# A change to a kernel

A Trainium2 kernel in raw Bass. Each change is traced through the code before it is run; then its result is given, and at the end why.

## The inputs

From the reference program:

~~~python
kernel_name = 'mk_gnn_preln_d4_gnn_r32_41ba97'
~~~

The reference program's inputs, by name, type and shape:

~~~text
x: float32 [3125, 128]
src: int32 [103125]
dst: int32 [103125]
edge_attr_64: float32 [103125, 64]
edge_type_100: int32 [103125]
L0_gnn_msg_w1: float32 [192, 128]
L0_gnn_msg_b1: float32 [128]
L0_gnn_msg_w2: float32 [128, 128]
L0_gnn_msg_b2: float32 [128]
L0_gnn_upd_w1: float32 [256, 128]
L0_gnn_upd_b1: float32 [128]
L0_gnn_upd_w2: float32 [128, 128]
L0_gnn_upd_b2: float32 [128]
L1_gnn_W: float32 [128, 128]
L1_gnn_attn: float32 [256]
L1_gnn_rel_emb: float32 [100, 1]
L2_gnn_W: float32 [128, 128]
L2_gnn_b: float32 [128]
L3_gnn_W_self: float32 [128, 128]
L3_gnn_b_self: float32 [128]
L3_gnn_W_neigh: float32 [128, 128]
L3_gnn_b_neigh: float32 [128]
~~~

## The kernel

This version passes the check below. Parts that the changes do not touch are left out, as marked.

~~~python
from contextlib import ExitStack
import concourse.bass as bass
from concourse import mybir
F32 = mybir.dt.float32
F16 = mybir.dt.float16
BF16 = mybir.dt.bfloat16
I32 = mybir.dt.int32
ALU = mybir.AluOpType
ACT = mybir.ActivationFunctionType
AX = mybir.AxisListType
ds = bass.ds
P = 128
D = 128
N = 3125
NT = -(-N // P)
NP = NT * P
# ... lines 17 to 38 left out
BANK = 512
CUTS = [(a, min(a + BANK, NP)) for a in range(0, NP, BANK)]
# ... lines 41 to 47 left out
class Chain:
    def __init__(self, eng, sem, count=None):
        self.eng, self.sem, self.value = eng, sem, [0] if count is None else count
    def __call__(self, ins):
        ins.then_inc(self.sem, 1)
        self.value[0] += 1
        self.eng.wait_ge(self.sem, self.value[0])
def build(nc, x, src, dst, ea, et, w1, b1, w2, b2, u1, c1, u2, c2,
# ... lines 56 to 60 left out
    with ExitStack() as top:
        def tsb(name, shape, dt=F32):
            return top.enter_context(nc.sbuf_tensor(name, shape, dt))
        def sem(name):
            return top.enter_context(nc.semaphore(name))
        X = tsb("X", [P, NT, D])
        H = tsb("H", [P, NT, D])
        HT = tsb("HT", [P, NP])
        ident = tsb("ident", [P, P])
        iota128 = tsb("iota128", [P, P])
        stats = tsb("stats", [P, NT, 6])
        mv = tsb("mv", [P, NT, 2])
        rstd = tsb("rstd", [P, NT])
        nbias = tsb("nbias", [P, NT])
        eps = tsb("eps", [P, 1])
        ones = tsb("ones", [P, P])
# ... lines 77 to 80 left out
        S = tsb("S", [P, NT + 1, D + 1])
        wl = {}
# ... lines 83 to 91 left out
        mid = ExitStack()
        def msb(name, shape, dt=F32):
            return mid.enter_context(nc.sbuf_tensor(name, shape, dt))
        tilei = msb("tilei", [1, 3, TT], I32)
        keep = msb("keep", [P, TT])
        PN = msb("PN", [P, NT + 1, 3, D], BF16)
        s_ln = {name: sem("ln_" + name) for name in ("stats", "root", "h", "turned", "copied", "chain")}
# ... lines 99 to 146 stand in the diff
            lo = sb("lo", [P, 2, EC])
            tile = sb("tile", [P, 2, EC])
            binf = sb("binf", [P, EC])
# ... lines 150 to 163 left out
            with ExitStack() as ctx:
# ... lines 165 to 168 left out
                def fb(name, shape, dt=F32):
                    return ctx.enter_context(nc.sbuf_tensor(name, shape, dt))
# ... lines 171 to 199 left out
                tp = ctx.enter_context(nc.psum_tensor("ln_tp0", [P, 2, BANK], F32))
# ... lines 201 to 205 left out
                s_ld = sem("p_weights")
                s_pd = sem("p_padding")
                s_z = sem("p_zero_row")
# ... lines 209 to 212 left out
                s_mm = sem("p_counted")
                s_hc = sem("p_counts_copied")
# ... lines 215 to 351 left out
                            nc.vector.tensor_copy(HT[:, 4 * g * P:(4 * g + k) * P], tp[:, g % 2, 0:k * P]).then_inc(s_ln["copied"], 1)
# ... lines 353 to 471 left out
                    nc.tensor.transpose(hist[:, 0, P:2 * P], wl["W1"][:], ident[:]).then_inc(s_w, 1)
# ... lines 473 to 558 left out
                def load(eng, i, b, h):
                    c0 = (i * 2 + h) * CH
                    eav = ea[0:(P - 1) * EC, :].rearrange("(p c) d -> p c d", c=EC)
                    eng.dma_start(ef[0:PW, b, h, :, :], eav[0:PW, ds(c0, CH), :]).then_inc(s_row[b][h], 16)
                    eng.dma_start(ef[PW:P - 1, b, h, :, :], eav[PW:P - 1, ds(c0, CH), :]).then_inc(s_row[b][h], 16)
# ... lines 564 to 598 left out
                    def turned(i, h, first):
                        n = i * 2 + h
                        if not first:
                            act.wait_ge(s_lk, n - 1)
                        act.wait_ge(s_tt, n + 1)
                        nc.scalar.activation(ohT[:, h, 0:3, :], tq[:, 0:3, :], ACT.Copy)
                        nc.scalar.activation(ohT[0:QP, h, 3, :], tq[0:QP, 3, :], ACT.Copy).then_inc(s_ot, 1)
# ... lines 606 to 813 left out
        with ExitStack() as ctx:
            def sb(name, shape, dt=F32):
                return ctx.enter_context(nc.sbuf_tensor(name, shape, dt))
# ... lines 817 to 857 left out
            def load(eng, m, r):
                eng.dma_start(rt[:, 2 * r:2 * r + 2, :, :].rearrange("p k j w -> p (k j) w"),
                              sv[ds(m, 1)].squeeze(0)).then_inc(s_rt[r], 16)
# ... lines 861 to 873 left out
                def step(i, k):
                    n = i * RING + k
                    rows = loads(nc, mybir.EngineType.SP, tilei[0:1, 2, ds(n * G, G)], DUMMY + SUMS * G - 1)
                    for j in range(G):
                        sp.wait_ge(s_acc, n * G + j + 1)
                        sp.dma_start(ar[:, ds(rows[j], P, NT), :].rearrange("a p c -> p a c"),
                                     acc[:, k % SUMS, j, :].rearrange("p (a c) -> p a c", a=2)).then_inc(s_w[k % SUMS], 16)
# ... lines 881 to 1005 left out
                def step(i, k, first):
                    one, two = not (first and k < 1), not (first and k < 2)
                    turn(i, k, first)
                    if one:
                        tiles(back(i, k, 1), back(i, k, 2) if two else None, first)
                    if two:
                        group_sums(*back(i, k, 2), first)
# ... lines 1013 to 1022 left out
            def _(dve):
# ... lines 1024 to 1103 left out
                add(LOOPS - 1, RING - 1, False)
                sums(LOOPS - 1, RING - 3, False, place(LOOPS - 1, RING - 3))
                for k in (RING - 2, RING - 1):
                    for j in range(G):
                        collect(LOOPS - 1, k, False, j)
                    sums(LOOPS - 1, k, False, place(LOOPS - 1, k))
        mid.close()
# ... lines 1111 to 1119 stand in the diff
            DG = lay.enter_context(nc.sbuf_tensor("DG", [P, NP], F32))
            R = 5
            assert NT % R == 0
            blocks = ExitStack()
            ab = blocks.enter_context(nc.sbuf_tensor("ab", [P, R, NT, P], F32))
            s_ab = [sem("m_load%d" % r) for r in range(R)]
            with ExitStack() as ctx:
                def sb(name, shape, dt=F32):
                    return ctx.enter_context(nc.sbuf_tensor(name, shape, dt))
                def pb(name, shape, dt=F32):
                    return ctx.enter_context(nc.psum_tensor(name, shape, dt))
# ... lines 1131 to 1138 left out
                tp = pb("u_tp", [P, 2, BANK])
                mm = pb("u_mm", [P, 2, BANK])
                po = pb("u_po", [P, 2, BANK])
                hp = pb("u_hp", [P, BANK])
                pss = pb("u_pss", [P, BANK // 2, 2])
                s_t = sem("u_sums_turned")
# ... lines 1145 to 1147 left out
                s_h = sem("u_hidden")
                s_y = sem("u_hidden_02")
                s_hc = sem("u_hidden_done")
                s_o = sem("u_out")
                s_x = sem("u_x")
                s_sq = sem("u_root")
                s_nb = sem("u_scales")
                s_nh = sem("u_nodes")
                s_nt = sem("u_nodes_turned")
                s_nc = sem("u_nodes_copied")
# ... lines 1158 to 1164 left out
                def tiles(c):
                    return range(4 * c, min(4 * c + 4, NT))
                @block.sync
                def _(sp):
                    for r in range(R):
                        sp.dma_start(ab[:, r, :, :], arv[0, r, :, :, :]).then_inc(s_ab[r], 16)
# ... lines 1171 to 1206 left out
                    def nodes(c):
                        if c >= 1:
                            pe.wait_ge(s_nc, c)
                        pe.wait_ge(s_nh, c + 1)
                        for t in tiles(c):
                            last = nc.tensor.transpose(hp[:, t % 4 * P:(t % 4 + 1) * P], H[:, t, :], ident[:])
                        last.then_inc(s_nt, 1)
# ... lines 1214 to 1240 left out
                def _(act):
# ... lines 1242 to 1256 left out
                    def root(c):
                        t = tiles(c)
                        act.wait_ge(s_x, c + 1)
                        act.wait_ge(s_ch, 2 * c + 2)
                        nc.scalar.activation(rstd[:, t[0]:t[0] + len(t)], mv[:, t[0]:t[0] + len(t), 1], ACT.Sqrt,
                                             bias=eps[:, 0:1]).then_inc(s_sq, 1)
                    def normal(c):
                        act.wait_ge(s_nb, c + 1)
                        for t in tiles(c):
                            last = nc.scalar.activation(H[:, t, :], X[:, t, :], ACT.Relu, bias=nbias[:, t:t + 1],
                                                        scale=rstd[:, t:t + 1])
# ... lines 1268 to 1281 left out
                def _(dve):
# ... lines 1283 to 1290 left out
                    def update(c):
# ... lines 1292 to 1294 left out
                        nc.vector.tensor_tensor(X[:, t[0]:t[0] + k, :], X[:, t[0]:t[0] + k, :],
                                                po[:, c % 2, 0:k * P].rearrange("p (t d) -> p t d", d=D), ALU.add).then_inc(s_x, 1)
                        dve.wait_ge(s_x, c + 1)
# ... lines 1298 to 1303 left out
                    def scale(c):
                        t = tiles(c)
                        a, b = t[0], t[0] + len(t)
                        dve.wait_ge(s_sq, c + 1)
                        nc.vector.reciprocal(rstd[:, a:b], rstd[:, a:b]).then_inc(s_rc, 1)
                        dve.wait_ge(s_rc, c + 1)
                        nc.vector.scalar_tensor_tensor(nbias[:, a:b], mv[:, a:b, 0], -1.0, rstd[:, a:b],
                                                       ALU.mult, ALU.mult).then_inc(s_nb, 1)
                    def copy(c):
                        a, b = CUTS[c]
                        dve.wait_ge(s_nt, c + 1)
                        nc.vector.tensor_copy(HT[:, a:b], hp[:, 0:b - a]).then_inc(s_nc, 1)
# ... lines 1316 to 1318 left out
                    for c in range(NC + 2):
                        if c + 1 < NC:
                            leaky(c + 1)
                        if c < NC:
                            update(c)
                        if 1 <= c < NC + 1:
                            scale(c - 1)
                        if c >= 2:
                            copy(c - 2)
                    dve.wait_ge(s_pe, 1)
                    nc.vector.tensor_copy(sd[:], pss[:, 0:NT, 1])
# ... lines 1330 to 1335 stand in the diff
                    dve.wait_ge(s_pe, 3)
                    link(nc.vector.tensor_scalar(mn[:, 0:1], hp[:, P:P + 1], -1.0, None, ALU.add))
                    nc.vector.tensor_scalar(ss[:, 2, :], ss[:, 0, :], mn[:, 0:1], None, ALU.subtract)
            with ExitStack() as ctx:
                un = ctx.enter_context(nc.sbuf_tensor("un", [P, NT, P], F32))
                MXv = MX[:].rearrange("p (q d) -> p q d", q=NT)
                BIG = 1e30
                s_ld = s_ab
                s_un = sem("m_where_no_edge")
                s_mx = sem("m_max")
                s_ago = sem("m_act_passed")
                block = ctx.enter_context(nc.Block())
                @block.sync
                def _(sp):
                    def load(s, r):
                        sp.dma_start(ab[:, r, :, :], arv[0, ds(s, 1), :, :, :].squeeze(0)).then_inc(s_ld[r], 16)
                    with sp.Fori(1, NT // R) as i:
                        for r in range(R):
                            sp.wait_ge(s_un, ((i - 1) * R + r) * 2 + 2)
                            load(i * R + r, r)
                @block.scalar
                def _(act):
                    def step(i, first):
                        for r in range(R):
                            s = i * R + r
                            act.wait_ge(s_ld[r], i * 16 + 16)
                            for h, (a, b) in enumerate(HALF):
                                if not (first and r == 0):
                                    act.wait_ge(s_mx, s * 2 + h - 1)
                                act.sem_inc(s_ago, 1)
                                nc.scalar.activation(un[:, a:b, :], ab[:, r, a:b, :], ACT.Relu, bias=ss[:, 2, ds(s, 1)],
                                                     scale=-BIG).then_inc(s_un, 1)
# ... lines 1368 to 1372 left out
                    def step(s, first):
                        for h, (a, b) in enumerate(HALF):
                            dve.wait_ge(s_un, s * 2 + h + 1)
                            if not first:
                                dve.wait_ge(s_mx, s * 2 + h - 1)
                            nc.vector.scalar_tensor_tensor(MXv[:, a:b, :], un[:, a:b, :], ss[:, 2, ds(s, 1)], MXv[:, a:b, :],
                                                           ALU.subtract, ALU.min).then_inc(s_mx, 1)
# ... lines 1380 to 1384 left out
            DN = lay.enter_context(nc.sbuf_tensor("DN", [P, 2, BANK], F32))
            with ExitStack() as ctx:
# ... lines 1387 to 1389 left out
                tp = ctx.enter_context(nc.psum_tensor("x_tp", [P, 2, BANK], F32))
                pr = ctx.enter_context(nc.psum_tensor("x_pr", [2 * NT, BANK], F32))
                s_t = sem("x_turned")
# ... lines 1393 to 1412 left out
                def _(dve):
                    link = Chain(dve, s_chain, chained)
                    for c, (a, b) in enumerate(CUTS):
                        dve.wait_ge(s_t, c + 1)
# ... lines 1417 to 1419 left out
                    dve.wait_ge(s_r, len(CUTS))
# ... lines 1421 to 1431 left out
                    nc.vector.tensor_scalar(dinv[:, 2, :], DEG[:], 1.0, None, ALU.add).then_inc(s_rd, 1)
# ... lines 1433 to 1435 left out
                def _(act):
                    act.wait_ge(s_rd, 1)
                    nc.scalar.activation(dinv[:, 1, :], dinv[:, 2, :], ACT.Sqrt).then_inc(s_a, 1)
                @block.sync
                def _(sp):
                    sp.dma_start(bbc[:], bb2.partition_broadcast(P)).then_inc(s_l, 16)
                    sp.wait_ge(s_l, 16)
                    sp.wait_ge(s_mc, 1)
                    sp.dma_start(nodes_row.rearrange("a (t p) -> (a t) p", p=P), dT[:]).then_inc(s_b, 16)
                    sp.wait_ge(s_b, 16)
                    sp.dma_start(RB[:].rearrange("p a n -> p (a n)"),
# ... lines 1447 to 1604 stand in the diff
        NSG = NT // SG
        assert NT % SG == 0
        PIECE = [(c, g) for c in range(NC) for g in range(NSG)] * 2
        s_gld = [sem("g_load%d" % r) for r in range(SLOTS)]
        s_gpc = sem("g_pieces_used")
# ... lines 1610 to 1616 left out
        def gsb(name, shape, dt=F32):
            return gat.enter_context(nc.sbuf_tensor(name, shape, dt))
        ab = gsb("gab", [P, SLOTS, SG, BANK])
        hw = gsb("ghw", [P, NT, D])
        self_ = gsb("g_own", [P, NT, D])
        AG = gsb("g_sums", [P, 2, BANK])
        def tiles(c):
            return range(4 * c, min(4 * c + 4, NT))
        def load_piece(sp, m):
            c, g = PIECE[m]
            a, b = CUTS[c]
            sp.dma_start(ab[:, m % SLOTS, :, 0:b - a],
                         arv[0, g * SG:(g + 1) * SG, :, a // P:b // P, :].rearrange("s p q c -> p s (q c)")).then_inc(s_gld[m % SLOTS], 16)
        def gather_chunk(pe, num, turn, c, between):
# ... lines 1631 to 1634 left out
            for s in range(NT):
                m = n * NSG + s // SG
                if s % SG == 0:
                    pe.wait_ge(s_gld[m % SLOTS], 16 * (m // SLOTS + 1))
# ... lines 1639 to 1642 left out
                if s % SG == SG - 1:
                    last.then_inc(s_gpc, 1)
# ... lines 1645 to 1655 left out
        def copy_sums(act, num, turn, c):
            a, b = CUTS[c]
            n = turn * NC + c
            act.wait_ge(s_gpc, (n + 1) * NSG)
            if c >= 2:
                act.wait_ge(s_gt, n - 1)
            nc.scalar.activation(AG[:, c % 2, 0:b - a], num[:, c % 2, 0:b - a], ACT.Copy).then_inc(s_ga, 1)
        def weigh(pe, zp, turn, c, w):
            n = turn * NC + c
            if c >= 2:
                pe.wait_ge(s_gw, n - 1)
            for t in tiles(c):
# ... lines 1668 to 1677 stand in the diff
            def pb(name, shape, dt=F32):
                return ctx.enter_context(nc.psum_tensor(name, shape, dt))
            Z = sb("c_z", [P, 2, BANK])
            Q = sb("c_q", [P, 2, BANK])
            V = sb("c_v", [P, 2, BANK])
            zp = pb("c_zp", [P, 2, BANK])
            num = pb("c_num", [P, 2, BANK])
            tn = pb("c_tn", [P, 2, BANK])
# ... lines 1686 to 1709 stand in the diff
                    last.then_inc(s_nt, 1)
                for c in range(NC):
                    weigh(pe, zp, 0, c, "W2")
                for c in range(NC):
# ... lines 1714 to 1716 left out
                    if c >= 2:
                        between[14] = lambda c=c: nodes(c - 2)
                    gather_chunk(pe, num, 0, c, between)
# ... lines 1720 to 1723 left out
            def _(act):
                def stationary(c):
                    act.wait_ge(s_gz, c + 1)
                    for t in tiles(c):
                        last = nc.scalar.activation(hw[:, t, :], zp[:, c % 2, t % 4 * P:(t % 4 + 1) * P], ACT.Copy,
                                                    scale=dinv[:, 0, t:t + 1])
                    last.then_inc(s_gw, 1)
                def exp(c):
                    w = CUTS[c][1] - CUTS[c][0]
                    act.wait_ge(s_zm, c + 1)
# ... lines 1734 to 1743 stand in the diff
                    last.then_inc(s_nh, 1)
                for c in range(NC):
                    stationary(c)
                for c in range(NC):
                    copy_sums(act, num, 0, c)
                    exp(c)
                    nodes(c)
            @block.vector
            def _(dve):
# ... lines 1753 to 1759 left out
                def mish(c):
# ... lines 1761 to 1772 left out
                    dve.wait_ge(s_e, c + 1)
                    link(nc.vector.scalar_tensor_tensor(q, q, 2.0, q, ALU.add, ALU.mult))
                    link(nc.vector.tensor_scalar(v, q, 2.0, None, ALU.add))
                    nc.vector.reciprocal(v, v)
                    link(nc.vector.tensor_tensor(z, z, q, ALU.mult))
                    link(nc.vector.tensor_tensor(z, z, v, ALU.mult))
                    xs = X[:, t0:t0 + k, :].rearrange("p t d -> p (t d)")
                    nc.vector.tensor_tensor(xs, xs, z, ALU.add).then_inc(s_gx, 1)
                    dve.wait_ge(s_gx, c + 1)
                    for u in tiles(c):
                        last = nc.vector.bn_stats(stats[:, u, :], X[:, u, :])
                    link(last)
# ... lines 1785 to 1797 stand in the diff
                for c in range(NC):
                    mish(c)
                    if c >= 1:
                        nodes(c - 1)
                nodes(NC - 1)
        with ExitStack() as ctx:
            def sb(name, shape, dt=F32):
                return ctx.enter_context(nc.sbuf_tensor(name, shape, dt))
            def pb(name, shape, dt=F32):
                return ctx.enter_context(nc.psum_tensor(name, shape, dt))
            Z = sb("Z3", [P, 2, BANK])
            zp = pb("f_zp", [P, 2, BANK])
            num = pb("f_num", [P, 2, BANK])
# ... lines 1811 to 1817 left out
            def _(sp):
                for m in range(NC * NSG + SLOTS, 2 * NC * NSG):
                    sp.wait_ge(s_gpc, m - SLOTS + 1)
                    load_piece(sp, m)
                for c in range(NC):
                    sp.wait_ge(s_gx, NC + c + 1)
                    a, b = CUTS[c]
                    if c < NC - 1:
                        sp.dma_start(out[a:b, :].rearrange("(t p) d -> p t d", p=P), X[:, a // P:b // P, :]).then_inc(s_out, 16)
                    else:
                        sp.dma_start(out[a:N, :], X[0:NR, NT - 1, :]).then_inc(s_out, 16)
# ... lines 1829 to 1852 left out
            def _(act):
                for c in range(NC):
                    act.wait_ge(s_gz, NC + c + 1)
                    k = len(tiles(c))
                    nc.scalar.activation(hw[:, 4 * c:4 * c + k, :].rearrange("p t d -> p (t d)"), zp[:, c % 2, 0:k * P],
                                         ACT.Copy).then_inc(s_gw, 1)
                for c in range(NC):
                    copy_sums(act, num, 1, c)
# ... lines 1861 to 1905 left out
~~~

## The check

Each version is built for the chip and then run in the instruction-level simulator with its race detector on. The run must end, and the outputs must be finite and agree with the reference within bounds. A version can fail by a data race, a semaphore race, a deadlock, NaN or inf, wrong values, a read of memory that it has not written, or a refusal by the build. The simulator fills memory that was never written with NaN and refuses most reads of bytes that still belong to an earlier tile. The race detector takes semaphore waits and drains, with what follows from them, as order. Queue order serves between TensorE's matmuls and transposes, except in the row-tile case below; on another engine it does not order a compute instruction's write after an earlier compute instruction's read, whatever the distance. It also counts as data races, when nothing orders them, two engines on one PSUM bank and 32-partition quadrant, reads included; two matmuls from different row tiles of one tiling mode into one bank and quadrant; and two Pool instructions in which different Q7 cores both read or both write the same 16 partitions, the cores being counted from each operand's start partition. A wait on an engine's compute instruction covers its earlier compute instructions. Most reads of SBUF or PSUM bytes last written under another tensor's name are refused, padding included.

## Change 1, to the kernel above

~~~diff
--- before.py
+++ after.py
@@ -99,48 +99,6 @@
         s_chain = sem("dve_chain")
         chained = [0]
         NQ = -(-NT // 4)
-        def layernorm(r, ahead=None):
-            with ExitStack() as ctx:
-                tp = ctx.enter_context(nc.psum_tensor("ln_tp%d" % r, [P, 2, BANK], F32))
-                block = ctx.enter_context(nc.Block())
-                if ahead:
-                    @block.sync
-                    def _(sp):
-                        ahead(sp)
-                @block.vector
-                def _(dve):
-                    link = Chain(dve, s_ln["chain"], [2 * r])
-                    for t in range(NT):
-                        last = nc.vector.bn_stats(stats[:, t, :], X[:, t, :])
-                    link(last)
-                    for t in range(NT):
-                        last = nc.vector.bn_aggr(mv[:, t, :], stats[:, t, :])
-                    last.then_inc(s_ln["stats"], 1)
-                    dve.wait_ge(s_ln["root"], r + 1)
-                    link(nc.vector.reciprocal(rstd[:], rstd[:]))
-                    nc.vector.scalar_tensor_tensor(nbias[:], mv[:, :, 0], -1.0, rstd[:],
-                                                   ALU.mult, ALU.mult).then_inc(s_ln["stats"], 1)
-                    for g in range(NQ):
-                        k = min(4, NT - 4 * g)
-                        dve.wait_ge(s_ln["turned"], r * NQ + g + 1)
-                        nc.vector.tensor_copy(HT[:, 4 * g * P:(4 * g + k) * P], tp[:, g % 2, 0:k * P]).then_inc(s_ln["copied"], 1)
-                @block.scalar
-                def _(act):
-                    act.wait_ge(s_ln["stats"], 2 * r + 1)
-                    nc.scalar.activation(rstd[:], mv[:, :, 1], ACT.Sqrt, bias=eps[:, 0:1]).then_inc(s_ln["root"], 1)
-                    act.wait_ge(s_ln["stats"], 2 * r + 2)
-                    for t in range(NT):
-                        nc.scalar.activation(H[:, t, :], X[:, t, :], ACT.Relu, bias=nbias[:, t:t + 1],
-                                             scale=rstd[:, t:t + 1]).then_inc(s_ln["h"], 1)
-                @block.tensor
-                def _(pe):
-                    for t in range(NT):
-                        pe.wait_ge(s_ln["h"], r * NT + t + 1)
-                        if t % 4 == 0 and t >= 8:
-                            pe.wait_ge(s_ln["copied"], r * NQ + t // 4 - 1)
-                        last = nc.tensor.transpose(tp[:, t // 4 % 2, (t % 4) * P:(t % 4 + 1) * P], H[:, t, :], ident[:])
-                        if t % 4 == 3 or t == NT - 1:
-                            last.then_inc(s_ln["turned"], 1)
         with ExitStack() as srt:
             def sb(name, shape, dt=F32):
                 return srt.enter_context(nc.sbuf_tensor(name, shape, dt))
@@ -1111,9 +1069,8 @@
         arv = ar.rearrange("a (s p q) c -> a s p q c", p=P, q=NT)
         HALF = [(0, 12), (12, NT)]
         assert HALF[0][1] * P % BANK == 0
-        PIECES = [[(a, b) for a, b in CUTS if lo_ * P <= a < hi_ * P] for lo_, hi_ in HALF]
         with ExitStack() as lay:
-            ss = lay.enter_context(nc.sbuf_tensor("ss", [P, 4, NT], F32))
+            ss = lay.enter_context(nc.sbuf_tensor("ss", [P, 5, NT], F32))
             sd = lay.enter_context(nc.sbuf_tensor("sd", [P, NT], F32))
             mn = lay.enter_context(nc.sbuf_tensor("mn", [P, 2], F32))
             MX = lay.enter_context(nc.sbuf_tensor("MX", [P, NP], F32))
@@ -1330,6 +1287,7 @@
                     link(nc.vector.tensor_copy(ss[:, 0, :], pss[:, 0:NT, 0]))
                     nc.vector.tensor_scalar(ss[:, 1, :], ss[:, 0, :], 0.01, None, ALU.mult)
                     nc.vector.tensor_scalar(ss[:, 3, :], ss[:, 0, :], 0.99, None, ALU.mult)
+                    nc.vector.tensor_scalar(ss[:, 4, :], ss[:, 0, :], -0.01, None, ALU.mult)
                     nc.vector.tensor_reduce(m1[:], ss[:, 0, :], AX.X, ALU.min).then_inc(s_dv, 1)
                     dve.wait_ge(s_pe, 2)
                     nc.vector.tensor_reduce(m2[:], hp[0:1, 0:P], AX.X, ALU.min).then_inc(s_dv, 1)
@@ -1447,158 +1405,271 @@
                                  nodes_row.rearrange("a n -> (a n)").partition_broadcast(P)).then_inc(s_b, 16)
                     sp.wait_ge(s_b, 32)
             with ExitStack() as ctx:
-                arb = ctx.enter_context(nc.sbuf_tensor("arb", [P, 2, NT, P], F32))
-                ex = ctx.enter_context(nc.sbuf_tensor("ex", [P, 2, 13, P], F32))
-                rx = ctx.enter_context(nc.sbuf_tensor("rx", [P, NT, P], F32))
-                hw = ctx.enter_context(nc.sbuf_tensor("hw", [P, D], F32))
-                tmp2 = ctx.enter_context(nc.sbuf_tensor("tmp2", [P, NT, P], F32))
+                def sb(name, shape, dt=F32):
+                    return ctx.enter_context(nc.sbuf_tensor(name, shape, dt))
+                LOADS = 3
+                DT = 4
+                ROWT = [b - a - DT for a, b in HALF]
                 NB = len(CUTS)
+                DIAG = (NB, 0)
+                DROW = ((NB - 1, P), (1, 0))
+                RW = 3 * P
+                STEPS = [(h, s) for h in range(2) for s in range(NT)]
+                GROUPS = [[c for c, (a, b) in enumerate(CUTS) if lo_ * P <= a < hi_ * P] for lo_, hi_ in HALF]
+                arb = sb("arb", [P, LOADS, 2, 13, P])
+                ex = sb("ex", [P, 3, 13, P])
+                rx = sb("rx", [P, 2, 13, P])
+                tmp2 = sb("tmp2", [P, 2, max(ROWT), P])
+                H2 = sb("H2", [P, HALF[0][1], D])
+                zb = sb("zb", [1, BANK])
+                dgm = sb("dgm", [P, DT, P])
+                dens = sb("dens", [P, NT])
+                rden = sb("rden", [P, NT])
                 num = ctx.enter_context(nc.psum_tensor("num", [P, NB + 1, BANK], F32))
-                zb = ctx.enter_context(nc.sbuf_tensor("zb", [1, BANK], F32))
-                DENS = [[(0, NB, 0, 0, 512), (32, NB, 0, 512, 1024), (64, NB, 0, 1024, 1536)],
-                        [(96, NB, 0, 1536, 2048), (0, NB - 1, P, 2048, 2432), (32, NB - 1, P, 2432, 2816),
-                         (64, NB - 1, P, 2816, NP)]]
                 RBv = RB[:].rearrange("p a (q d) -> p a q d", q=NT)
-                s_ld = [sem("w_load_a"), sem("w_load_b")]
+                s_ld = [sem("w_load%d" % r) for r in range(LOADS)]
                 s_t = sem("w_exponents")
-                s_e = sem("w_exp")
-                s_ax = sem("w_edge_weights")
-                s_rx = sem("w_relation_weights")
+                s_e = sem("w_capped_exp_diagonal")
+                s_wt = sem("w_edge_and_relation_weights")
+                s_dg = sem("w_diagonal_products")
                 s_mm = sem("w_products")
-                s_w = sem("w_stationary")
                 s_z = sem("w_zero")
-                s_ago = sem("w_act_passed")
-                blk = ExitStack()
-                block = blk.enter_context(nc.Block())
+                s_ev = sem("q_sums_copied")
+                s_tr = sem("q_rows_turned")
+                s_dc = sem("q_denominators")
+                s_o = sem("q_out")
+                s_x = sem("q_x")
+                s_st = sem("n_moments")
+                s_sq = sem("n_root")
+                s_nb = sem("n_scales")
+                s_h = sem("n_nodes")
+                s_ht = sem("n_nodes_turned")
+                s_hc = sem("n_nodes_copied")
+                block = ctx.enter_context(nc.Block())
+                def tiles(c):
+                    return range(4 * c, min(4 * c + 4, NT))
+                def shared(c):
+                    return num[:, NB if c % 2 == 0 else 2, :]
+                def nodes2(t):
+                    return H2[:, t, :] if t < HALF[0][1] else H[:, t, :]
                 @block.sync
                 def _(sp):
-                    def load(s, h):
+                    for k, (h, s) in enumerate(STEPS):
                         a, b = HALF[h]
-                        sp.dma_start(arb[:, :, a:b, :].rearrange("p a q d -> p a (q d)"),
-                                     arv[:, ds(s, 1), :, a:b, :].squeeze(1).rearrange("a p q c -> p a (q c)")).then_inc(s_ld[h], 16)
-                    load(0, 0)
-                    load(0, 1)
-                    with sp.Fori(1, NT) as s:
-                        for h in range(2):
-                            sp.wait_ge(s_ax, s * 2 + h - 1)
-                            sp.wait_ge(s_rx, s * 2 + h - 1)
-                            load(s, h)
+                        if k >= LOADS:
+                            sp.wait_ge(s_wt, 2 * (k - LOADS) + 2)
+                            sp.wait_ge(s_dg, k - LOADS + 1)
+                        sp.dma_start(arb[:, k % LOADS, :, 0:b - a, :].rearrange("p a q d -> p a (q d)"),
+                                     arv[:, s, :, a:b, :].rearrange("a p q c -> p a (q c)")).then_inc(s_ld[k % LOADS], 16)
                 @block.scalar
                 def _(act):
-                    def exp(s, h):
+                    def exp(k):
+                        h, s = STEPS[k]
+                        n, r = HALF[h][1] - HALF[h][0], ROWT[h]
+                        e = ex[:, k % 3, :, :]
+                        act.wait_ge(s_t, k + 1)
+                        nc.scalar.activation(e[:, r:n, :], e[:, r:n, :], ACT.Relu, bias=ss[:, 4, s:s + 1],
+                                             scale=-1.0).then_inc(s_e, 1)
+                        nc.scalar.activation(e[:, 0:r, :], e[:, 0:r, :], ACT.Exp, bias=ss[:, 1, s:s + 1]).then_inc(s_e, 1)
+                        act.wait_ge(s_e, 3 * k + 2)
+                        nc.scalar.activation(e[:, r:n, :], e[:, r:n, :], ACT.Exp, scale=-1.0).then_inc(s_e, 1)
+                    def evacuate(h):
+                        bank, o = DROW[h]
+                        act.wait_ge(s_mm, NT * (h + 1))
+                        nc.scalar.activation(DN[:, h, 0:RW], num[:, bank, o:o + RW], ACT.Copy).then_inc(s_ev, 1)
+                        for c in GROUPS[h]:
+                            a, b = CUTS[c]
+                            nc.scalar.activation(DG[:, a:b], num[:, c, 0:b - a], ACT.Copy).then_inc(s_ev, 1)
+                    def root(h):
                         a, b = HALF[h]
-                        act.wait_ge(s_t, s * 2 + h + 1)
-                        act.sem_inc(s_ago, 1)
-                        nc.scalar.activation(ex[:, h, 0:b - a, :], ex[:, h, 0:b - a, :], ACT.Exp,
-                                             bias=ss[:, 1, ds(s, 1)]).then_inc(s_e, 1)
-                    def step(s, first):
-                        exp(s, 0)
-                        if not first:
-                            act.wait_ge(s_mm, s * 2)
-                        act.sem_inc(s_ago, 1)
-                        nc.scalar.activation(hw[:], H[:, ds(s, 1), :].squeeze(1), ACT.Copy).then_inc(s_w, 1)
-                        exp(s, 1)
-                    step(0, True)
-                    with act.Fori(1, NT) as s:
-                        step(s, False)
-                @block.vector
-                def _(dve):
-                    nc.vector.memset(zb[:], 0.0).then_inc(s_z, 1)
-                    def exponent(s, h, first):
-                        a, b = HALF[h]
-                        if not first:
-                            dve.wait_ge(s_rx, s * 2 + h - 1)
-                        nc.vector.scalar_tensor_tensor(ex[:, h, 0:b - a, :], RBv[:, 0, a:b, :], ss[:, 3, ds(s, 1)],
-                                                       RBv[:, 1, a:b, :], ALU.add, ALU.max).then_inc(s_t, 1)
-                    def step(s, first, final):
-                        for h, (a, b) in enumerate(HALF):
-                            if h == 0:
-                                exponent(s, 1, first)
-                            elif not final:
-                                exponent(s + 1, 0, False)
-                            e = ex[:, h, 0:b - a, :]
-                            dve.wait_ge(s_e, s * 2 + h + 1)
-                            dve.wait_ge(s_ld[h], s * 16 + 16)
-                            if not first:
-                                dve.wait_ge(s_mm, s * 2 + h - 1)
-                            nc.vector.scalar_tensor_tensor(tmp2[:, a:b, :], e, 2.0, arb[:, 0, a:b, :], ALU.min,
-                                                           ALU.mult).then_inc(s_ax, 1)
-                            nc.vector.scalar_tensor_tensor(rx[:, a:b, :], e, 2.0, arb[:, 1, a:b, :], ALU.min,
-                                                           ALU.mult).then_inc(s_rx, 1)
-                    exponent(0, 0, True)
-                    step(0, True, False)
-                    with dve.Fori(1, NT - 1) as s:
-                        step(s, False, False)
-                    step(NT - 1, False, True)
-                @block.tensor
-                def _(pe):
-                    pe.wait_ge(s_z, 1)
-                    for bank in (NB - 1, NB):
-                        nc.tensor.matmul(num[:, bank, :], ones[0:1, :], zb[:], start=True, stop=False, skip_group_check=True)
-                    def step(s, first, final):
-                        pe.wait_ge(s_w, s + 1)
-                        for h in range(2):
-                            pe.wait_ge(s_ax, s * 2 + h + 1)
-                            for p, bank, o, a, b in DENS[h]:
-                                nc.tensor.matmul(num[p:p + 1, bank, o:o + b - a], ones[:, 0:1],
-                                                 tmp2[:].rearrange("p q d -> p (q d)")[:, a:b],
-                                                 start=False, stop=final, skip_group_check=True)
-                            pe.wait_ge(s_rx, s * 2 + h + 1)
-                            for a, b in PIECES[h]:
-                                last = nc.tensor.matmul(num[:, a // BANK, 0:b - a], hw[:],
-                                                        rx[:].rearrange("p q d -> p (q d)")[:, a:b],
-                                                        start=first and a // BANK < NB - 1, stop=final, skip_group_check=True)
-                            last.then_inc(s_mm, 1)
-                    step(0, True, False)
-                    with pe.Fori(1, NT - 1) as s:
-                        step(s, False, False)
-                    step(NT - 1, False, True)
-                blk.close()
-                with nc.Block() as block:
-                    @block.vector
-                    def _(dve):
-                        nc.vector.tensor_copy(DN[:, 0, :], num[:, NB - 1, :])
-                        for c, (a, b) in enumerate(CUTS[0::2]):
-                            nc.vector.tensor_copy(DG[:, a:b], num[:, 2 * c, 0:b - a])
-                    @block.scalar
-                    def _(act):
-                        nc.scalar.activation(DN[:, 1, :], num[:, NB, :], ACT.Copy)
-                        for c, (a, b) in enumerate(CUTS[1::2]):
-                            nc.scalar.activation(DG[:, a:b], num[:, 2 * c + 1, 0:b - a], ACT.Copy)
-            with ExitStack() as ctx:
-                pden = ctx.enter_context(nc.psum_tensor("q_den", [P, 4, BANK], F32))
-                dens = ctx.enter_context(nc.sbuf_tensor("dens", [P, NT], F32))
-                po = ctx.enter_context(nc.psum_tensor("q_po", [P, 2, BANK], F32))
-                rden = ctx.enter_context(nc.sbuf_tensor("rden", [P, NT], F32))
-                s_d = sem("q_denominators")
-                s_o = sem("q_out")
-                s_x = sem("q_x")
-                block = ctx.enter_context(nc.Block())
-                @block.tensor
-                def _(pe):
-                    for t in range(NT):
-                        g, bank, o = (t // 4, 1, t % 4 * P) if t < 16 else ((t - 16) // 3, 0, P + (t - 16) % 3 * P)
-                        last = nc.tensor.matmul(pden[:, g, t:t + 1], DN[32 * g:32 * g + 1, bank, o:o + P],
-                                                ones[32 * g:32 * g + 1, 0:1], start=True, stop=True)
-                        if t in (15, NT - 1):
-                            last.then_inc(s_d, 1)
-                    for t in range(NT):
-                        if t >= 2:
-                            pe.wait_ge(s_x, t - 1)
-                        nc.tensor.matmul(po[:, t % 2, 0:D], DG[:, t * P:(t + 1) * P], wl["W1"][:], start=True, stop=True).then_inc(s_o, 1)
+                        act.wait_ge(s_st, h + 1)
+                        nc.scalar.activation(rstd[:, a:b], mv[:, a:b, 1], ACT.Sqrt, bias=eps[:, 0:1]).then_inc(s_sq, 1)
+                    def nodes(c):
+                        act.wait_ge(s_nb, 1 if c in GROUPS[0] else 2)
+                        for t in tiles(c):
+                            last = nc.scalar.activation(nodes2(t), X[:, t, :], ACT.Relu, bias=nbias[:, t:t + 1],
+                                                        scale=rstd[:, t:t + 1])
+                        last.then_inc(s_h, 1)
+                    def turned(c):
+                        a, b = CUTS[c]
+                        act.wait_ge(s_ht, c + 1)
+                        nc.scalar.activation(HT[:, a:b], shared(c)[:, 0:b - a], ACT.Copy).then_inc(s_hc, 1)
+                    for k in range(len(STEPS)):
+                        exp(k)
+                        if k == NT + 1:
+                            evacuate(0)
+                        if k == NT + 12:
+                            root(0)
+                        if k in (NT + 15, NT + 16, NT + 17):
+                            nodes(k - NT - 15)
+                        if k in (NT + 18, NT + 19, NT + 20):
+                            turned(k - NT - 18)
+                    evacuate(1)
+                    root(1)
+                    for c in GROUPS[1]:
+                        nodes(c)
                 @block.vector
                 def _(dve):
                     link = Chain(dve, s_chain, chained)
-                    dve.wait_ge(s_d, 2)
-                    for a, b, g in [(4 * g, 4 * g + 4, g) for g in range(4)] + [(16 + 3 * g, 19 + 3 * g, g) for g in range(3)]:
-                        last = nc.vector.tensor_copy(dens[:, a:b], pden[:, g, a:b])
-                    link(last)
-                    link(nc.vector.tensor_scalar(rden[:], dens[:], 1e-30, None, ALU.max))
-                    link(nc.vector.reciprocal(rden[:], rden[:]))
-                    for t in range(NT):
-                        dve.wait_ge(s_o, t + 1)
-                        nc.vector.scalar_tensor_tensor(X[:, t, :], po[:, t % 2, 0:D], rden[:, t:t + 1], X[:, t, :],
-                                                       ALU.mult, ALU.add).then_inc(s_x, 1)
+                    def exponent(k):
+                        h, s = STEPS[k]
+                        a, b = HALF[h]
+                        if k >= 3:
+                            dve.wait_ge(s_mm, k - 2)
+                        nc.vector.scalar_tensor_tensor(ex[:, k % 3, 0:b - a, :], RBv[:, 0, a:b, :], ss[:, 3, s:s + 1],
+                                                       RBv[:, 1, a:b, :], ALU.add, ALU.max).then_inc(s_t, 1)
+                    def weights(k):
+                        h, s = STEPS[k]
+                        n, r = HALF[h][1] - HALF[h][0], ROWT[h]
+                        dve.wait_ge(s_e, 3 * k + 2)
+                        dve.wait_ge(s_ld[k % LOADS], 16 * (k // LOADS + 1))
+                        if k >= 2:
+                            dve.wait_ge(s_mm, k - 1)
+                        nc.vector.scalar_tensor_tensor(tmp2[:, k % 2, 0:r, :], ex[:, k % 3, 0:r, :], 2.0, arb[:, k % LOADS, 0, 0:r, :],
+                                                       ALU.min, ALU.mult).then_inc(s_wt, 1)
+                        dve.wait_ge(s_e, 3 * k + 3)
+                        nc.vector.scalar_tensor_tensor(rx[:, k % 2, 0:n, :], ex[:, k % 3, 0:n, :], 2.0, arb[:, k % LOADS, 1, 0:n, :],
+                                                       ALU.min, ALU.mult).then_inc(s_wt, 1)
+                    def diagonals(h):
+                        a, b = HALF[h]
+                        dve.wait_ge(s_mm, NT * (h + 1))
+                        link(nc.vector.tensor_tensor(dgm[:], num[:, DIAG[h], :].rearrange("p (q d) -> p q d", d=P),
+                                                     ident[:].unsqueeze(1).to_broadcast([P, DT, P]), ALU.mult))
+                        link(nc.vector.tensor_reduce(dens[:, b - DT:b], dgm[:], AX.X, ALU.add))
+                    def denominators(h):
+                        a, b = HALF[h]
+                        dve.wait_ge(s_tr, h + 1)
+                        for g in range(-(-ROWT[h] // 3)):
+                            n = min(3, ROWT[h] - 3 * g)
+                            last = nc.vector.tensor_copy(dens[:, a + 3 * g:a + 3 * g + n],
+                                                         num[:, 2, 0:n * P].rearrange("p (q d) -> p q d", d=P)[:, :, 32 * g])
+                        link(last)
+                        link(nc.vector.tensor_scalar(rden[:, a:b], dens[:, a:b], 1e-30, None, ALU.max))
+                        nc.vector.reciprocal(rden[:, a:b], rden[:, a:b]).then_inc(s_dc, 1)
+                        dve.wait_ge(s_dc, h + 1)
+                    def update(c):
+                        dve.wait_ge(s_o, c + 1)
+                        for t in tiles(c):
+                            last = nc.vector.scalar_tensor_tensor(X[:, t, :], shared(c)[:, t % 4 * P:(t % 4 + 1) * P], rden[:, t:t + 1],
+                                                                  X[:, t, :], ALU.mult, ALU.add)
+                        last.then_inc(s_x, 1)
+                        dve.wait_ge(s_x, c + 1)
+                        for t in tiles(c):
+                            last = nc.vector.bn_stats(stats[:, t, :], X[:, t, :])
+                        link(last)
+                    def moments(h):
+                        for t in range(*HALF[h]):
+                            last = nc.vector.bn_aggr(mv[:, t, :], stats[:, t, :])
+                        last.then_inc(s_st, 1)
+                    def scales(h):
+                        a, b = HALF[h]
+                        dve.wait_ge(s_sq, h + 1)
+                        link(nc.vector.reciprocal(rstd[:, a:b], rstd[:, a:b]))
+                        nc.vector.scalar_tensor_tensor(nbias[:, a:b], mv[:, a:b, 0], -1.0, rstd[:, a:b],
+                                                       ALU.mult, ALU.mult).then_inc(s_nb, 1)
+                    nc.vector.memset(zb[:], 0.0).then_inc(s_z, 1)
+                    exponent(0)
+                    for k in range(len(STEPS)):
+                        if k + 1 < len(STEPS):
+                            exponent(k + 1)
+                        weights(k)
+                        if k == NT + 3:
+                            diagonals(0)
+                        if k == NT + 5:
+                            denominators(0)
+                        if k == NT + 8:
+                            update(0)
+                        if k == NT + 9:
+                            update(1)
+                        if k == NT + 11:
+                            update(2)
+                            moments(0)
+                        if k == NT + 14:
+                            scales(0)
+                    diagonals(1)
+                    denominators(1)
+                    for c in GROUPS[1]:
+                        update(c)
+                    moments(1)
+                    scales(1)
+                    for c in GROUPS[1]:
+                        a, b = CUTS[c]
+                        dve.wait_ge(s_ht, c + 1)
+                        nc.vector.tensor_copy(HT[:, a:b], shared(c)[:, 0:b - a]).then_inc(s_hc, 1)
+                @block.tensor
+                def _(pe):
+                    def clear(bank):
+                        nc.tensor.matmul(num[:, bank, :], ones[0:1, :], zb[:], start=True, stop=False, skip_group_check=True)
+                    def products(k):
+                        h, s = STEPS[k]
+                        a, b = HALF[h]
+                        n, r = b - a, ROWT[h]
+                        final = s == NT - 1
+                        pe.wait_ge(s_e, 3 * k + 3)
+                        pe.wait_ge(s_ld[k % LOADS], 16 * (k // LOADS + 1))
+                        for j in range(DT):
+                            last = nc.tensor.matmul(num[:, DIAG[h], j * P:(j + 1) * P], ex[:, k % 3, r + j, :], arb[:, k % LOADS, 0, r + j, :],
+                                                    start=False, stop=final, skip_group_check=True)
+                        last.then_inc(s_dg, 1)
+                        bank, o = DROW[h]
+                        pe.wait_ge(s_wt, 2 * k + 1)
+                        flat = tmp2[:, k % 2, :, :].rearrange("p q d -> p (q d)")
+                        for g in range(-(-r // 3)):
+                            w = min(RW, r * P - g * RW)
+                            nc.tensor.matmul(num[32 * g:32 * g + 1, bank, o:o + w], ones[:, 0:1], flat[:, g * RW:g * RW + w],
+                                             start=False, stop=final, skip_group_check=True)
+                        pe.wait_ge(s_wt, 2 * k + 2)
+                        flat = rx[:, k % 2, :, :].rearrange("p q d -> p (q d)")
+                        for c in GROUPS[h]:
+                            ca, cb = CUTS[c]
+                            last = nc.tensor.matmul(num[:, c, 0:cb - ca], H[:, s, :], flat[:, ca - a * P:cb - a * P],
+                                                    start=(s == 0 and c < NB - 1), stop=final, skip_group_check=True)
+                        last.then_inc(s_mm, 1)
+                    def turn_rows(h):
+                        pe.wait_ge(s_ev, (1 + len(GROUPS[0]), 2 + len(GROUPS[0]))[h])
+                        if h == 1:
+                            pe.wait_ge(s_hc, len(GROUPS[0]))
+                        for j in range(3):
+                            last = nc.tensor.transpose(num[:, 2, j * P:(j + 1) * P], DN[:, h, j * P:(j + 1) * P], ident[:])
+                        last.then_inc(s_tr, 1)
+                    def out_products(c):
+                        pe.wait_ge(s_dc, 1 if c in GROUPS[0] else 2)
+                        pe.wait_ge(s_ev, c + (2 if c in GROUPS[0] else 3))
+                        if c >= 2:
+                            pe.wait_ge(s_x, c - 1)
+                        for t in tiles(c):
+                            last = nc.tensor.matmul(shared(c)[:, t % 4 * P:(t % 4 + 1) * P], DG[:, t * P:(t + 1) * P], wl["W1"][:],
+                                                    start=True, stop=True)
+                        last.then_inc(s_o, 1)
+                    def turn_nodes(c):
+                        pe.wait_ge(s_h, c + 1)
+                        if c >= 2:
+                            pe.wait_ge(s_hc, c - 1)
+                        for t in tiles(c):
+                            last = nc.tensor.transpose(shared(c)[:, t % 4 * P:(t % 4 + 1) * P], nodes2(t), ident[:])
+                        last.then_inc(s_ht, 1)
+                    pe.wait_ge(s_z, 1)
+                    clear(NB)
+                    clear(NB - 1)
+                    for k in range(len(STEPS)):
+                        if k == NT:
+                            pe.wait_ge(s_ev, 3)
+                            clear(0)
+                            clear(1)
+                        products(k)
+                        if k == NT + 4:
+                            turn_rows(0)
+                        if k in (NT + 6, NT + 7):
+                            out_products(k - NT - 6)
+                        if k == NT + 9:
+                            out_products(2)
+                        if k in (NT + 17, NT + 18, NT + 19):
+                            turn_nodes(k - NT - 17)
+                    turn_rows(1)
+                    for c in GROUPS[1]:
+                        out_products(c)
+                    for c in GROUPS[1]:
+                        turn_nodes(c)
         SG = 5
         SLOTS = 5
         NC = len(CUTS)
@@ -1668,10 +1739,6 @@
                 o = t % 4 * P
                 last = nc.tensor.matmul(zp[:, c % 2, o:o + P], HT[:, t * P:(t + 1) * P], wl[w][:], start=True, stop=True)
             last.then_inc(s_gz, 1)
-        def first_loads(sp):
-            for m in range(SLOTS):
-                load_piece(sp, m)
-        layernorm(1, first_loads)
         with ExitStack() as ctx:
             def sb(name, shape, dt=F32):
                 return ctx.enter_context(nc.sbuf_tensor(name, shape, dt))
@@ -1686,24 +1753,23 @@
             hp = pb("c_hp", [P, 2, BANK])
             s_zm = sem("c_clamped")
             s_e = sem("c_exp")
-            s_mv = sem("c_moments")
-            s_sq = sem("c_root")
-            s_nb = sem("c_scales")
-            s_nh = sem("c_nodes")
-            s_nt = sem("c_nodes_turned")
-            s_nc = sem("c_nodes_copied")
+            s_mv = s_st
+            s_nh = s_h
+            s_nt = s_ht
+            s_nc = s_hc
             block = ctx.enter_context(nc.Block())
             @block.sync
             def _(sp):
-                for m in range(SLOTS, NC * NSG + SLOTS):
-                    sp.wait_ge(s_gpc, m - SLOTS + 1)
+                for m in range(NC * NSG + SLOTS):
+                    if m >= SLOTS:
+                        sp.wait_ge(s_gpc, m - SLOTS + 1)
                     load_piece(sp, m)
             @block.tensor
             def _(pe):
                 def nodes(c):
-                    pe.wait_ge(s_nh, c + 1)
+                    pe.wait_ge(s_nh, NC + c + 1)
                     if c >= 2:
-                        pe.wait_ge(s_nc, c - 1)
+                        pe.wait_ge(s_nc, NC + c - 1)
                     for t in tiles(c):
                         o = t % 4 * P
                         last = nc.tensor.transpose(hp[:, c % 2, o:o + P], H[:, t, :], ident[:])
@@ -1734,10 +1800,10 @@
                     nc.scalar.activation(Q[:, c % 2, 0:w], Q[:, c % 2, 0:w], ACT.Exp).then_inc(s_e, 1)
                 def nodes(c):
                     t = tiles(c)
-                    act.wait_ge(s_mv, c + 1)
+                    act.wait_ge(s_mv, 2 + c + 1)
                     nc.scalar.activation(rstd[:, t[0]:t[0] + len(t)], mv[:, t[0]:t[0] + len(t), 1], ACT.Sqrt,
                                          bias=eps[:, 0:1]).then_inc(s_sq, 1)
-                    act.wait_ge(s_nb, c + 1)
+                    act.wait_ge(s_nb, 2 + c + 1)
                     for u in t:
                         last = nc.scalar.activation(H[:, u, :], X[:, u, :], ACT.Relu, bias=nbias[:, u:u + 1],
                                                     scale=rstd[:, u:u + 1])
@@ -1785,13 +1851,13 @@
                     for u in tiles(c):
                         last = nc.vector.bn_aggr(mv[:, u, :], stats[:, u, :])
                     last.then_inc(s_mv, 1)
-                    dve.wait_ge(s_sq, c + 1)
+                    dve.wait_ge(s_sq, 2 + c + 1)
                     link(nc.vector.reciprocal(rstd[:, t0:t0 + k], rstd[:, t0:t0 + k]))
                     nc.vector.scalar_tensor_tensor(nbias[:, t0:t0 + k], mv[:, t0:t0 + k, 0], -1.0, rstd[:, t0:t0 + k],
                                                    ALU.mult, ALU.mult).then_inc(s_nb, 1)
                 def nodes(c):
                     a, b = CUTS[c]
-                    dve.wait_ge(s_nt, c + 1)
+                    dve.wait_ge(s_nt, NC + c + 1)
                     nc.vector.tensor_copy(HT[:, a:b], hp[:, c % 2, 0:b - a]).then_inc(s_nc, 1)
                 for c in range(NC):
                     self_terms(c)
~~~

### Trace

1. Hunks in order.
- Hunk 1 removes `layernorm` (PSUM `ln_tp`, waits on `s_ln`).
- Hunk 2 drops `PIECES` and widens `ss` to [P,5,NT].
- Hunk 3 adds the VectorE write `ss[:, 4, :] = -0.01 * ss[:, 0, :]`.
- Hunk 4 merges three blocks into one unrolled block of 50 steps. New SBUF tensors: `arb`, `ex`, `rx`, `tmp2`, `H2`, `dgm`. One PSUM tensor `num` of 8 banks. 17 new semaphores.
- Hunk 5 removes `first_loads` and the call `layernorm(1, ...)`.
- Hunks 6 to 8 reuse `s_st, s_sq, s_nb, s_h, s_ht, s_hc` with offsets 2 and NC, and move the first loads into the block.

2. Constants. NT=25, NB=7, ROWT=[8,9], GROUPS=[[0,1,2],[3,4,5,6]], DIAG=(7,0), DROW=((6,128),(1,0)), RW=384. `shared(c)` is bank 7 for even c and bank 2 for odd c. Half 0 accumulates in banks 0, 1, 2, 7 and in bank 6 columns 128..511. Half 1 accumulates in banks 3, 4, 5, bank 6 columns 0..127, bank 0 and bank 1.

3. Space per partition. The old main block held arb 25600, ex 13312, rx 12800, hw 512, tmp2 12800, zb 2048: 67072 bytes. The new one holds arb 39936, ex 19968, rx 13312, tmp2 9216, H2 6144, zb 2048, dgm 2048, dens and rden 200: 92872 bytes. Visible tensors alive beside it are X, H, HT, S, MX, DG (about 77000), RB (25600), DN 4096 and constants under 4000, about 203600 in all against roughly 212992 usable. Some allocations and the close of `blocks` are left out, so the total cannot be formed.

4. Deadlock around k=25? TensorE waits `s_ev >= 3` before products(25). ScalarE issues evacuate(0) after exp(26), which needs exponent(26). That needs `s_mm >= 24` and follows weights(24), which needs `s_mm >= 23`. Products(24) brings `s_mm` to 25 without ScalarE's evacuation, so evacuate(0) runs. turned(0) after exp(43) needs turn_nodes(0), which follows products(42) and nodes(0) at k=40. turn_nodes(2) after products(44) waits `s_hc >= 1`, raised at k=43. No cycle forms.

5. Rings.
- `arb` slot k%3 is reloaded after `s_wt >= 2(k-3)+2` and `s_dg >= k-2`, which cover both readers. Each slot has its own semaphore.
- `ex` slot k%3 is rewritten after `s_mm >= k-2`, that is after products(k-3), which itself waited on `s_wt` and `s_e` of that step.
- `tmp2` and `rx` slot k%2 are rewritten after `s_mm >= k-1`.
- In exp(k) the second Exp over `e[:, r:n]` waits `s_e >= 3k+2`, covering the Relu.

6. `ss[:, 4, :]` is written after the `link` on `ss[:, 0, :]` and read several blocks later. The Relu gives max(-e - ss1, 0) and Exp with scale -1 gives min(exp(e + ss1), 1). The old code capped at 2.0. These agree only if the exponent stays at or below 0; RB is built in lines left out, so this stays open.

7. Written-bits. The Trainium skill, "PSUM — Partial Sum Buffer", states that a first matmul clears the bits of its whole bank on the quadrants it writes. `clear(7)` and `clear(6)` write zeros to all 128 partitions and 512 columns, so later `start=False` matmuls add onto zero. Chunk 6 gets `start=False` through `c < NB - 1` and lands on the zeroed columns 0..127. `clear(0)` and `clear(1)` follow `s_ev >= 3`, which covers the copies of banks 6, 0 and 1.

8. Bank 6 across the halves. evacuate(0) reads it first (`s_ev` = 1), and products(25) writes columns 0..127 after `s_ev >= 3`. That closes. For h=0, g=2 only 256 columns are written; the remaining 128 hold the cleared zeros, so DN is fully defined.

9. Bank 7, half 0. diagonals(0) waits `s_mm >= 25`. The next writer is out_products(0), behind `s_dc >= 1`, raised later on VectorE. Bank 2: turn_rows(0) waits `s_ev >= 4`, the copy of bank 2. denominators(0) waits `s_tr >= 1`, and out_products(1) waits `s_dc >= 1`. out_products(2) waits `s_x >= 1`. turn_nodes(0) and (1) follow `s_h`, which follows `s_nb`, `s_sq`, `s_st` and so update(2). All are ordered.

10. Tail, bank 0. evacuate(1) reads bank 1 and banks 3 to 6 on ScalarE while diagonals(1) reads bank 0 on VectorE: different banks. turn_rows(1) writes bank 2 after `s_hc >= 3`, which covers turned(1), and after `s_ev >= 5`, the DN copy.

11. Tail, banks 2 and 7. out_products(3) writes bank 2 after `s_dc >= 2` and `s_ev >= 6`. out_products(4) writes bank 7, last read by turned(2), covered by the earlier `s_hc >= 3`. out_products(5) waits `s_x >= 4`, out_products(6) waits `s_x >= 5`. turn_nodes(3) follows `s_h >= 4`, hence moments(1) and all updates. turn_nodes(5) waits `s_hc >= 4`, the VectorE copy of chunk 3.

12. Can different increments meet a wait on `s_hc`? ScalarE raises it to 3. VectorE's first increment follows `s_ht >= 4`, issued on TensorE after `s_hc >= 3`, so the counts are ordered. `act.wait_ge(s_e, 3k+2)` counts in-order increments of one engine.

13. `H` as a stationary operand. nodes(0..2) write `H2`, leaving `H` intact during half 1. nodes(3..6) overwrite `H[:, 12:25]` after evacuate(1) waited `s_mm >= 50`. `H[:, 0:12]` stays stale, but the next block reads `HT` in `weigh` and rewrites `H` before transposing it.

14. Same-engine hazards.
- `dgm` is rewritten after the `link` on its reduce.
- `dens` and `rden` use disjoint columns per half, and update follows `s_dc`.
- `bn_stats` follows `s_x`, `bn_aggr` follows a `link`.
- `X` tiles of half 0 are read by nodes after `s_nb`.
- `rstd[a:b]` is rooted after `s_st`, inverted after `s_sq`, read after `s_nb`.

15. Indices. `dens[:, a+3g+j]` reads column 32g of transposed block j, which is row 32g, columns j*128 onward: tile 3g+j. The diagonals give tiles b-4..b-1, matching `r + j`. VectorE takes at most one PSUM input in each new instruction.

16. Row tiles. `clear` is a K=1 matmul followed by K=128 matmuls into the same bank; the tiling modes differ. Both clears use row 0.

17. Later block. `s_st, s_sq, s_nb` end at 2 and `s_h, s_ht, s_hc` at 7, matching the offsets. The removed `layernorm` waits served only its own buffers; the first loads now follow the block boundary.

18. Weighing. No unordered access, cycle or stale read was found. The open points are the SBUF total and the cap of step 6, both resting on lines left out. The riskiest new access is the reuse of bank 2 by turn_rows(1), closed by `pe.wait_ge(s_hc, len(GROUPS[0]))`. A pass is forecast.

Verdict before the run: it passes the check (chance of passing: 64 in 100).

### Result

The version passed the check. It also gave the right result on a Trainium2 chip.

## Why change 1 passed

A near version failed with a data race:

~~~text
PsumBankConflict: PSUM bank conflict (core 0): PE WRITE(num) and the earlier DVE READ(num) both use PSUM bank 6, partitions 0-31, and nothing orders them: the earlier instruction is DVE instruction #6297 and engine PE is only synchronized with DVE instructions through #6293.
Prior Instruction I-9433 : DVE TensorCopy wait:S[w_products]>=25 out=[dt.float32@DN_set:[[1024, 128], [1, 384]]] in=[dt.float32@num_set+3200:[[4096, 128], [1, 384]]]  update:S[q_rows_copied]++1
[cut]
~~~

From that version to this one:

~~~diff
--- before.py
+++ after.py
@@ -1436,5 +1436,4 @@
                 s_z = sem("w_zero")
                 s_ev = sem("q_sums_copied")
-                s_dn = sem("q_rows_copied")
                 s_tr = sem("q_rows_turned")
                 s_dc = sem("q_denominators")
@@ -1476,5 +1475,7 @@
                         nc.scalar.activation(e[:, r:n, :], e[:, r:n, :], ACT.Exp, scale=-1.0).then_inc(s_e, 1)
                     def evacuate(h):
+                        bank, o = DROW[h]
                         act.wait_ge(s_mm, NT * (h + 1))
+                        nc.scalar.activation(DN[:, h, 0:RW], num[:, bank, o:o + RW], ACT.Copy).then_inc(s_ev, 1)
                         for c in GROUPS[h]:
                             a, b = CUTS[c]
@@ -1532,7 +1533,5 @@
                     def diagonals(h):
                         a, b = HALF[h]
-                        bank, o = DROW[h]
                         dve.wait_ge(s_mm, NT * (h + 1))
-                        nc.vector.tensor_copy(DN[:, h, 0:RW], num[:, bank, o:o + RW]).then_inc(s_dn, 1)
                         link(nc.vector.tensor_tensor(dgm[:], num[:, DIAG[h], :].rearrange("p (q d) -> p q d", d=P),
                                                      ident[:].unsqueeze(1).to_broadcast([P, DT, P]), ALU.mult))
@@ -1628,6 +1627,5 @@
                         last.then_inc(s_mm, 1)
                     def turn_rows(h):
-                        pe.wait_ge(s_dn, h + 1)
-                        pe.wait_ge(s_ev, len(GROUPS[0]))
+                        pe.wait_ge(s_ev, (1 + len(GROUPS[0]), 2 + len(GROUPS[0]))[h])
                         if h == 1:
                             pe.wait_ge(s_hc, len(GROUPS[0]))
@@ -1637,5 +1635,5 @@
                     def out_products(c):
                         pe.wait_ge(s_dc, 1 if c in GROUPS[0] else 2)
-                        pe.wait_ge(s_ev, c + 1)
+                        pe.wait_ge(s_ev, c + (2 if c in GROUPS[0] else 3))
                         if c >= 2:
                             pe.wait_ge(s_x, c - 1)
@@ -1656,5 +1654,5 @@
                     for k in range(len(STEPS)):
                         if k == NT:
-                            pe.wait_ge(s_ev, 2)
+                            pe.wait_ge(s_ev, 3)
                             clear(0)
                             clear(1)
~~~

The weak place is PSUM bank 6, shared by both halves: half 0 keeps its row sums in columns 128..511 (`DROW[0] = (NB - 1, P)`), and half 1 accumulates chunk 6 in columns 0..127 from `products(25)` on. The deciding rule is in the check and in the Trainium skill, "PSUM — Partial Sum Buffer": two engines on one bank and quadrant collide even at disjoint columns. The message agrees.

The near version copied `DN` on VectorE in `diagonals(h)` and raised `s_dn`, which only `turn_rows` waited on. `diagonals(0)` comes at `k == NT + 3` and itself waits only `s_mm >= 25`, and the VectorE waits before it reach only `s_mm >= 27`, so nothing ordered it against half 1's writes to bank 6 in `products(27)` and `products(28)`; from `products(29)` on, the `s_wt` wait covers it. The message names that copy, I-9433: `w_products >= 25`, offset 3200 = 6 × 512 + 128, 384 columns. The TensorE write is not printed; it is likely the chunk 6 matmul of `products`.

Here the copy is the first instruction of `evacuate(h)` on ScalarE and raises `s_ev`. At `k == NT`, `pe.wait_ge(s_ev, 3)` covers the copies of banks 6, 0 and 1 before `clear(0)`, `clear(1)` and `products(25)`. The near version on a chip: not run.

The trace in hindsight. Step 8 decided it, with the `s_ev >= 3` cover of step 7. Step 3 rested on left-out allocations and step 6 on the left-out build of `RB`; the build and the right result settle both doubts for these inputs. Step 18 named bank 2 in `turn_rows(1)` as the riskiest access, while the near version's run points to bank 6.

To carry over. When a change lets a second accumulation start in a PSUM bank whose other columns still wait to be copied out, find the TensorE wait that covers that copy and count that its value includes it; disjoint columns do not separate two engines on one bank and quadrant.
